# A change to a kernel

A Trainium2 kernel in raw Bass. Each change is traced through the code before it is run; then its result is given, and at the end why.

## The inputs

From the reference program:

~~~python
kernel_name = 'mk_seq_preln_d2_jaxref_r8_e4fa82'
~~~

The reference program's inputs, by name, type and shape:

~~~text
L0_attn_x: float32 [2, 1024, 256]
L0_attn_norm_w: float32 [256]
L0_attn_norm_b: float32 [256]
L0_attn_x_proj_w: float32 [256, 256]
L0_attn_dt_proj_w: float32 [256, 128]
L0_attn_dt_proj_b: float32 [256]
L0_attn_A_log: float32 [256, 64]
L0_attn_D_param: float32 [256]
L0_attn_out_proj_w: float32 [256, 256]
L0_ffn_Wg: float32 [256, 8]
L0_ffn_w1: float32 [8, 256, 1024]
L0_ffn_w2: float32 [8, 1024, 256]
L1_attn_Wq: float32 [256, 256]
L1_attn_bq: float32 [256]
L1_attn_Wk: float32 [256, 256]
L1_attn_bk: float32 [256]
L1_attn_Wv: float32 [256, 256]
L1_attn_bv: float32 [256]
L1_attn_Wo: float32 [256, 256]
L1_attn_bo: float32 [256]
L1_ffn_w_gate: float32 [1024, 256]
L1_ffn_w_up: float32 [1024, 256]
L1_ffn_w_down: float32 [256, 1024]
~~~

## The kernel

This version passes the check below. Parts that the changes do not touch are left out, as marked.

~~~python
from contextlib import ExitStack
from math import gcd
import numpy as np
import concourse.bass as bass
from concourse import mybir
P = 128
F32 = mybir.dt.float32
BF16 = mybir.dt.bfloat16
U32 = mybir.dt.uint32
ALU = mybir.AluOpType
ACT = mybir.ActivationFunctionType
AX = mybir.AxisListType
BATCH, SEQ, D = 2, 1024, 256
TOK = BATCH * SEQ
TILES = TOK // P
DH = D // P
RANK, STATE, CSPAN = 128, 64, 64
EXPERTS, FF = 8, 1024
CAP = -(-5 * TOK * 2 // (4 * EXPERTS))
SLOTS = EXPERTS * CAP
# ... lines 21 to 28 stand in the diff
        self.q, self.met = q, {}
    def wait_ge(self, sem, value):
        if value > self.met.get(id(sem), 0):
            self.q.wait_ge(sem, value)
            self.met[id(sem)] = value
class Tally:
    def __init__(self, sem):
        self.sem, self.n = sem, 0
    def up(self, by=1):
        self.n += by
        return by
class Kit:
    def __init__(self, nc, ctx):
        self.nc, self.ctx, self.named = nc, ctx, {}
        self.pe, self.act, self.dve = Queue(nc.tensor), Queue(nc.scalar), Queue(nc.vector)
        self.pool, self.sp = Queue(nc.gpsimd), Queue(nc.sync)
        psum = ctx.enter_context(nc.psum_tensor("psum", [P, 8 * 512], F32))
        self.psum = psum
        self.banks = [psum[:, 512 * i:512 * (i + 1)] for i in range(8)]
        self.products = [0] * 8
        self.dve_own = Tally(self.sem("dve_own"))
        self.act_own = Tally(self.sem("act_own"))
    def sem(self, name):
        if name not in self.named:
            self.named[name] = self.ctx.enter_context(self.nc.semaphore("s_" + name))
        return self.named[name]
    def sb(self, name, shape, dt=F32, ctx=None):
        return (ctx or self.ctx).enter_context(self.nc.sbuf_tensor(name, shape, dt))
    def dram(self, name, shape, dt=F32):
        return self.nc.dram_tensor(name, shape, dt).ap()
class BankTable:
    def __init__(self, k, banks, keys):
        self.of, count = {}, k.products
# ... lines 62 to 65 left out
        self.full = [k.sem(f"full{b}") for b in range(banks)]
        self.evac = [k.sem(f"evac{b}") for b in range(banks)]
        self.banks = k.banks
# ... lines 69 to 83 left out
T = 64
CHUNKS = TOK // T
CPB = SEQ // T
G = 16
GROUPS = P // G
ROWG = 4
RCH = P // ROWG
LAG = 2
# ... lines 92 to 97 left out
def build(nc, a, out):
    with ExitStack() as ctx:
        k = Kit(nc, ctx)
        sem = k.sem
        s = dict(parts_d=k.dram("parts_d", [NP, DH, P, TOK], BF16),
# ... lines 103 to 106 left out
                 ident=k.sb("ident", [P, P]), eps=k.sb("eps", [P, 1]),
                 slots=k.sb("slots", [P, 2, TILES], U32), shared=k.sb("shared", [P, P * P // 2]),
# ... lines 109 to 113 left out
        k.pool.q.memset(s["one"][:, :], 1.0).then_inc(sem("ones"), 1)
        with ExitStack() as scan_ctx:
            sb = lambda name, shape, dt=F32: k.sb(name, shape, dt, scan_ctx)
            s |= dict(cmat=sb("cmat", [P, BATCH, CSPAN]), cstat=sb("cstat", [P, CSPAN, 32]),
                      rows=sb("rows", [P, 2, RCH, T], BF16), zero=sb("zero", [P, DX]),
                      xdiag=sb("xdiag", [P, 2, BLKS, S // 2, P, 2], BF16), bstat=sb("bstat", [P, 2, BLKS, P], BF16),
# ... lines 120 to 126 stand in the diff
           ("sum", 1), ("turn", 2), ("split", 1), ("project", 2), ("scale", 3), ("softplus", 2),
           ("sum", 2), ("turn", 3), ("split", 2), ("project", 3), ("softplus", 3), ("sum", 3), ("split", 3))
def prepare_products():
    for step, blk in PREPARE:
        if step == "turn":
# ... lines 132 to 139 left out
def load_rows(k, s, c):
# ... lines 141 to 144 left out
    for at in range(S):
        k.sp.q.dma_start(s["xdiag"][NP * DH * at:NP * DH * (at + 1), buf, :, at // 2].rearrange("r b d e -> r b (d e)"),
                         x_src[at]).then_inc(ld, 16)
    for dh in range(DH):
# ... lines 149 to 157 left out
def prepare(k, a, s):
    pe, act, dve, pool, sp, sem = k.pe, k.act, k.dve, k.pool, k.sp, k.sem
    ident = s["ident"]
    with ExitStack() as ctx:
        sb = lambda name, shape, dt=F32: k.sb(name, shape, dt, ctx)
# ... lines 163 to 168 left out
        for n in range(2):
            dt_parts.append(sb(f"dt_parts{n}", [P, 3, DH, 512], BF16))
            x_parts.append(sb(f"x_parts{n}", [P, 3, 8 * D + 2], BF16))
            if n == 0:
# ... lines 173 to 178 left out
                mom = sb("mom", [P, TILES, 2])
# ... lines 180 to 185 left out
        stats = sb("stats", [P, TILES, 6])
        sd = sb("sd", [P, 2, TILES])
        rstd = sb("rstd", [P, 2, TILES])
# ... lines 189 to 272 left out
        def on_act():
# ... lines 274 to 285 left out
            act.wait_ge(sem("ones"), 1)
# ... lines 287 to 290 left out
                act.q.activation(sd[:, 0, t], mom[:, t, 1], ACT.Sqrt, bias=s["eps"][:, 0:1]).then_inc(sem("p_sd"), 1)
                act.wait_ge(sem("p_var"), n + 1)
                act.q.activation(sd[:, 1, t], var[:, t], ACT.Sqrt, bias=s["eps"][:, 0:1]).then_inc(sem("p_sd"), 1)
            def turn(blk):
# ... lines 295 to 359 left out
        def on_dve():
            own = k.dve_own
            def settle():
                dve.wait_ge(own.sem, own.n)
# ... lines 364 to 404 left out
            def turn(blk):
# ... lines 406 to 476 left out
        def on_pe():
            pe.wait_ge(sem("consts"), 32)
            pe.wait_ge(sem("w_first"), 48)
            def turn(blk):
# ... lines 481 to 540 left out
TOTAL = CHUNKS * GROUPS
NB = 3
NR = 4
HS = 5
ZEROS = 4
CT = P // T
# ... lines 547 to 569 stand in the diff
    def stamp(name, *args):
        nonlocal z, open_z
        if name in Z_WRITE:
            open_z = True
            return (name, *args, z)
# ... lines 575 to 580 stand in the diff
            blk, steps = routing[0]
            if ending and any(name in Z_WRITE for name, *args in steps[0]):
                return
            for name, *args in steps.pop(0):
                yield stamp(name, blk, *args)
            if not steps:
                routing.pop(0)
    def finish(i, what):
        nonlocal ending
        if what == "yT":
# ... lines 591 to 605 stand in the diff
            if hand_on:
                while open_z:
                    yield from advance()
                yield stamp("first", c)
            yield ("stream", gi)
# ... lines 611 to 614 left out
        for _ in range(1 if c < CHUNKS - 2 else 3):
# ... lines 616 to 620 left out
        for at, what in TILE_END:
# ... lines 622 to 628 left out
        if gi == 2 * GROUPS + 2:
            yield ("load_epilogue", 1)
        if j == GROUPS // 2 and 4 <= c < 4 + 2 * ZEROS:
            yield ("zero_slots", c - 4)
        if gi == TOTAL - 1:
# ... lines 634 to 639 stand in the diff
    with ExitStack() as ctx:
# ... lines 641 to 649 stand in the diff
        u0 = sb("u0", [P, 2, P + 32])
        w_out = sb("w_out", [P, DH, D])
        skip = sb("skip_c", [P, 2, DH, P])
# ... lines 653 to 670 stand in the diff
        bank_y, bank_z = k.banks[6], k.banks[7]
        schedule = list(scan_schedule())
        x1_at = {c: z + 1 for kind, *x in schedule if kind == "resid" for c, z in (x,)}
        u0_at = {c: z + 1 for kind, *x in schedule if kind == "first_out" for c, z in (x,)}
        n_carried = lambda gi: gi + 1 - GROUPS * (gi // (GROUPS * CPB) + 1)
        half_slot = lambda c, half: (2 * c + half) % HS
        first_d = lambda j, half: 64 * (j // 4) + 32 * half + 8 * (j % 4)
        weights = ((w_out, "w_out", "w_out"),
                   (wg, "w_gate8", "route_w"),
                   (tri_f, "c_tri", "route_w"),
                   (erow, "c_erow", "route_w"),
# ... lines 682 to 687 stand in the diff
                if i >= 2:
                    sp.wait_ge(sem("projected"), i - 1)
                    sp.wait_ge(sem("z_free"), x1_at[i - 2])
# ... lines 691 to 694 left out
            for kind, *x in schedule:
                if kind == "load_parts":
                    c = x[0]
                    sp.wait_ge(sem("inputs"), GROUPS * (c - 1))
# ... lines 699 to 704 left out
                elif kind == "resid":
                    c = x[0]
                    sp.wait_ge(sem("z_free"), x1_at[c])
                    sp.q.dma_start(s["x1_d"][c * P:(c + 1) * P, :], x1o[:, c % NR, :]).then_inc(sem(f"x1_st{c % NR}"), 16)
                elif kind == "load_epilogue":
                    load_epilogue(x[0])
                elif kind == "load_weights":
                    for tile, name, done in weights:
                        sp.q.dma_start(tile[:, :, :], a[name]).then_inc(sem(done), 16)
# ... lines 714 to 725 left out
                elif kind == "load_experts":
                    sp.wait_ge(sem("inputs"), TOTAL)
                    for e in range(2):
                        for w, name in zip(expert_weights(s["shared"]), ("w1", "w2")):
# ... lines 730 to 735 stand in the diff
                pe.wait_ge(sem(f"rows_ld{c % 2}"), ROWS_LD * (c // 2 + 1))
                if gi:
                    pe.wait_ge(sem("exp"), 2 * gi)
# ... lines 739 to 745 left out
            def stream(gi):
# ... lines 747 to 753 left out
                if gi >= 2:
                    pe.wait_ge(sem("scan"), gi - 1)
# ... lines 756 to 762 left out
            def y(c, js):
                if js[0] == 0:
                    pe.wait_ge(sem("scan"), GROUPS * (c + 1))
                    if c >= CT:
                        pe.wait_ge(sem("y_out"), c // CT)
                    pe.wait_ge(sem("c_placed"), c // CPB + 1)
                first, last = sorted((half_slot(c, 0), half_slot(c, 1)))
# ... lines 770 to 778 left out
            def project_out(c, dh, z):
                if dh == 0:
                    pe.wait_ge(sem(f"skip_ld{c % 2}"), 16 * (c // 2 + 1))
                    pe.wait_ge(sem("w_out"), 16)
                    pe.wait_ge(sem("z_free"), z)
                pe.q.matmul(bank_z[:, 0:256], y_t[:, dh, :], w_out[:, dh, :], start=dh == 0, stop=False)
                ins = pe.q.matmul(bank_z[:, 0:256], skip[:, c % 2, dh, :], w_out[:, dh, :], start=False, stop=dh == 1)
# ... lines 786 to 792 stand in the diff
                elif kind == "y":
                    y(*x)
                elif kind == "first":
# ... lines 796 to 798 left out
                    pe.wait_ge(sem("z_free"), z)
                    pe.q.matmul(bank_z[:, 384:512], bstat[0:n, c % 2, 0, :], xdiag[0:n, c % 2, 0, 0, :, 0], start=True, stop=True
                                ).then_inc(sem("first"), 1)
                elif kind == "yT":
                    c, z = x
                    pe.wait_ge(sem("y_out"), c + 1)
                    pe.wait_ge(sem("z_free"), z)
                    for th in range(2):
                        ins = pe.q.transpose(bank_z[:, th * P:(th + 1) * P], y_sb[:, th, :], ident[:, :])
                    ins.then_inc(sem("yT"), 1)
# ... lines 809 to 812 left out
                elif kind == "tr":
                    blk, i, z = x
                    at = ROUTED[blk][0] % NR
                    pe.wait_ge(normed.sem, blk + 1)
                    pe.wait_ge(sem("route_w"), 64)
                    pe.wait_ge(sem("z_free"), z)
# ... lines 819 to 842 stand in the diff
                for half in range(2):
                    e = 2 * gi + half
                    act.wait_ge(sem("prod"), gi + 1)
                    if gi >= NB:
                        act.wait_ge(sem("scan"), gi - NB + 1)
                    act.q.activation(decay[:, gi % NB, 8 * half:8 * half + 8, :], per_d(bank_a[half]), ACT.Exp
                                     ).then_inc(sem("exp"), 1)
                if gi:
                    hand_on(gi - 1)
            def hand_on(gi):
                if gi // GROUPS % CPB:
                    act.wait_ge(sem("inputs"), gi + 1)
                    act.wait_ge(sem("carry_made"), 2 * n_carried(gi))
                    act.q.copy(per_d(bank_in[gi % 2])[:, :, 0], carry[:, gi % NB, :]).then_inc(sem("handed_on"), 1)
# ... lines 857 to 866 left out
            sds, exps, tiles, firsts = Tally(sem("r_mom")), Tally(sem("r_sub")), Tally(sem("r_xT")), Tally(sem("first"))
            for kind, *x in schedule:
# ... lines 869 to 873 left out
                elif kind == "first_out":
# ... lines 875 to 877 left out
                    if c >= 2:
                        act.wait_ge(sem("carry_made"), 2 * n_carried(GROUPS * (c - 1) - 1))
                    act.q.copy(u0[:, c % 2, 0:P], bank_z[:, 384:512]).then_inc(sem("z_free"), 1)
                elif kind == "y":
                    c, js = x
                    if js[0] == 0 and c % CPB == 0:
                        place_c(c // CPB)
                elif kind == "y_out":
                    i = x[0]
                    act.wait_ge(sem("y"), CT * (i + 1))
                    if i:
                        act.wait_ge(sem("yT"), i)
                    for th in range(CT):
                        for half in range(2):
                            at = half_slot(CT * i + th, half) > half_slot(CT * i + th, 1 - half)
# ... lines 893 to 895 left out
                    ins.then_inc(sem("y_out"), 1)
                elif kind == "yt":
                    c, z = x
                    act.wait_ge(sem("yT"), c + 1)
                    if c:
                        act.wait_ge(sem("projected"), c)
                    yts = bank_z[:, 0:256].rearrange("p (th t j) -> p th t j", th=2, j=2)
                    act.q.copy(y_t[:, 0, :].rearrange("p (th t) -> p th t", th=2), yts[:, :, :, 0])
# ... lines 904 to 922 stand in the diff
                dve.wait_ge(own.sem, own.n)
            def stream(gi):
                if gi >= LAG:
                    scan(gi - LAG)
            def scan(gi):
# ... lines 928 to 932 left out
                if gi in (GROUPS, 2 * GROUPS):
                    dve.wait_ge(sem(f"parts_st{gi // GROUPS - 1}"), 2 * PARTS_ST)
                    dve.wait_ge(sem(f"x_st{gi // GROUPS - 1}"), 2 * X_ST - (X_LAST if gi > GROUPS else 0))
# ... lines 936 to 943 left out
                dve.q.tensor_tensor_scan(
                    out=h[:, half_slot(c, half), ch:ch + G, :].rearrange("p d t -> p (d t)"),
                    data0=decay[:, gi % NB, :, :].rearrange("p d t -> p (d t)"), data1=bank_in[gi % 2],
                    initial=0.0, op0=ALU.mult, op1=ALU.add).then_inc(sem("scan"), 1)
            def done(ins):
# ... lines 949 to 955 stand in the diff
                    continue
                if kind == "scan":
                    scan(*x)
                    continue
                if kind == "resid":
# ... lines 961 to 963 left out
                    if c >= NR:
                        dve.wait_ge(sem(f"x1_st{c % NR}"), 16 * (c // NR))
                    dve.wait_ge(sem("r_normed"), n_normed)
                    dve.q.tensor_tensor(x1o[:, c % NR, :], bank_z[:, 0:256], xres[:, c % 2, :], ALU.add
                                        ).then_inc(sem("z_free"), 1)
# ... lines 969 to 1100 stand in the diff
                    gi = x[0]
                    if gi == GROUPS * CPB // 4:
                        pool.wait_ge(sem("route_w"), 64)
                        pool.q.tensor_copy(tri[:, :, :], tri_f[:, :, :]).then_inc(sem("tri"), 1)
                    c, j = divmod(gi, GROUPS)
                    first = decay[:, gi % NB, :, 0]
                    pool.wait_ge(sem("exp"), 2 * gi + 2)
                    if c % CPB:
                        n, whole = n_carried(gi), carry[:, gi % NB, :]
                        half, ch = divmod(G * j, P // 2)
                        pool.wait_ge(sem("scan"), gi - GROUPS + 1)
# ... lines 1112 to 1115 left out
                        pool.wait_ge(sem("z_free"), u0_at[c])
# ... lines 1117 to 1119 left out
                        pool.q.tensor_tensor(whole.rearrange("p (h i) -> p h i", h=2), whole.rearrange("p (h i) -> p h i", h=2), own,
                                             ALU.add).then_inc(sem("carry_made"), 1)
                        pool.wait_ge(sem("carry_made"), 2 * n)
                    pool.q.memset(first, 0.0).then_inc(sem("carried"), 1)
                elif kind == "scatter":
# ... lines 1125 to 1131 stand in the diff
                    ).then_inc(sem("scattered"), 16)
            pool.wait_ge(sem("scattered"), 32 * TILES)
        on_sp()
# ... lines 1135 to 1142 left out
def experts(k, a, s, ctx, later):
    pe, act, dve, pool, sp, sem = k.pe, k.act, k.dve, k.pool, k.sp, k.sem
    sb = lambda name, shape, dt=F32: k.sb(name, shape, dt, ctx)
# ... lines 1146 to 1148 left out
    gate = sb("gate", [P, EXPERTS, ST])
    to_f, to = sb("to_f", [P, EXPERTS, ST]), sb("to", [P, EXPERTS, ST], U32)
# ... lines 1151 to 1154 left out
    ident = s["ident"]
# ... lines 1156 to 1168 left out
    def on_pe():
        def transposes(e):
            pe.wait_ge(sem(f"xd_ld{e % 2}"), 16 * (e // 2 + 1))
            for key in t_keys(e):
                _, _, dh, first, n = key
# ... lines 1174 to 1178 left out
        def up(e):
            weights_here(pe, e, "w1")
            for key in t_keys(e):
                pe.wait_ge(*table.is_evac(key))
            for key in u_keys(e):
                _, _, f, c = key
                pe.wait_ge(*table.is_free(key))
                for dh in range(DH):
                    ins = pe.q.matmul(table.bank(key)[:, 0:half_cap], w1[:, e % 2, dh, f * P:(f + 1) * P],
                                      xdt[:, e % 2, dh, c * half_cap:(c + 1) * half_cap], start=dh == 0, stop=dh == 1)
                ins.then_inc(*table.fulls(key))
# ... lines 1190 to 1206 left out
    def place(key):
        e = key[1]
        if key[0] == "t":
            _, _, dh, first, n = key
            return xdt[:, e % 2, dh, first * P:(first + n) * P], n * P
        if key[0] == "u":
            _, _, f, c = key
# ... lines 1214 to 1216 left out
        kind, e = key[0], key[1]
# ... lines 1218 to 1239 left out
    def on_dve():
        own = k.dve_own
        def done(ins):
            ins.then_inc(own.sem, own.up())
            dve.wait_ge(own.sem, own.n)
        def slot_info(e):
# ... lines 1246 to 1252 left out
            dve.q.tensor_tensor(gate[:, e, :], gate[:, e, :], col(GATE), ALU.add).then_inc(sem("slot_info"), 1)
# ... lines 1254 to 1302 left out
def rest(k, a, out, s):
    with ExitStack() as keep:
        sb = lambda name, shape, dt=F32: k.sb(name, shape, dt, keep)
# ... lines 1306 to 1311 left out
        def later():
            k.sp.q.dma_start(x1[:, :, :], s["x1_d"].rearrange("(i p) d -> p i d", p=P)).then_inc(k.sem("x1_ld"), 16)
            for name, tile in wts.items():
# ... lines 1315 to 1321 stand in the diff
BLOCKS = TILES // NT
PER_SEQ = TILES // BATCH
SECOND = [("ready", 0), ("tr", ("a", 0)), ("ready", 1),
          ("qkv", 0), ("tr", ("a", 1)), ("ready", 2), ("qkv", 1), ("bias", 0), ("bias", 1), ("heads", 0),
          ("tr", ("a", 2)), ("attend", 0), ("qkv", 2), ("ready", 3), ("attend", 1), ("ao", 0), ("tr", ("a", 3)),
# ... lines 1327 to 1348 left out
def second_layer(k, s, ctx, x1, wts, out):
    pe, act, dve, pool, sp, sem = k.pe, k.act, k.dve, k.pool, k.sp, k.sem
    sb = lambda name, shape, dt=F32: k.sb(name, shape, dt, ctx)
    ident, eps = s["ident"], s["eps"]
# ... lines 1353 to 1355 left out
    xl = sb("xl", [P, 2, NT, D])
    xt = sb("xt", [P, 2, DH, 512])
# ... lines 1358 to 1363 left out
    at = sb("at", [P, 2, 2, 512])
# ... lines 1365 to 1367 left out
    stats, mom = sb("l2_stats", [P, 2, TILES, 6]), sb("l2_mom", [P, 2, TILES, 2])
    sd, rstd = sb("l2_sd", [P, 2, TILES]), sb("l2_rstd", [P, 2, TILES])
    warm = sb("warm", [P, 1])
# ... lines 1371 to 1377 left out
    def placed(q):
        for i in range(2):
            q.wait_ge(sem(f"eo_st{i}"), 16 * ST * (EXPERTS // 2))
# ... lines 1381 to 1389 left out
    def on_dve():
# ... lines 1391 to 1394 left out
        def combine(blk):
            flat = lambda v: v.rearrange("p n d -> p (n d)")
            tiles = slice(NT * blk, NT * (blk + 1))
# ... lines 1398 to 1403 left out
        def norm(key):
            w, blk, no = int(key[0] == "m"), key[1], norm_no[key]
            tiles = tiles_of(blk)
# ... lines 1407 to 1511 left out
    def on_act():
# ... lines 1513 to 1515 left out
        def norm(key):
# ... lines 1517 to 1529 left out
        for step, x in SECOND:
# ... lines 1531 to 1536 left out
            elif step == "qkv":
                for hh in range(2):
                    key = ("q", x, hh)
                    act.wait_ge(*table.is_full(key))
                    act.q.activation(qt[:, hh, 512 * x:512 * (x + 1)], table.bank(key)[:, :], ACT.Relu,
                                     bias=s["bq"][:, hh:hh + 1]).then_inc(*table.evacs(key))
# ... lines 1543 to 1644 left out
    def on_sp():
        placed(sp)
        for blk in range(BLOCKS):
            if blk >= 2:
                sp.wait_ge(sem("x2"), NT * (blk - 1))
            for j in range(2):
                at = TOK * j + 512 * blk
                sp.q.dma_start(got[:, blk % 2, j, :, :], s["picked_d"][at:at + 512, :].rearrange("(n p) d -> p n d", p=P)
                               ).then_inc(sem(f"got{blk % 2}"), 16)
        for blk in range(BLOCKS):
# ... lines 1655 to 1667 left out
def lay_out(v):
# ... lines 1669 to 1673 left out
    proj = np.concatenate([dt_w, b_w, b_w, c_w, c_w])
# ... lines 1675 to 1718 left out
~~~

## The check

Each version is built for the chip and then run in the instruction-level simulator with its race detector on. The run must end, and the outputs must be finite and agree with the reference within bounds. A version can fail by a data race, a semaphore race, a deadlock, NaN or inf, wrong values, a read of memory that it has not written, or a refusal by the build. The simulator fills memory that was never written with NaN and refuses most reads of bytes that still belong to an earlier tile. The race detector takes semaphore waits and drains, with what follows from them, as order. Queue order serves between TensorE's matmuls and transposes, except in the row-tile case below; on another engine it does not order a compute instruction's write after an earlier compute instruction's read, whatever the distance. It also counts as data races, when nothing orders them, two engines on one PSUM bank and 32-partition quadrant, reads included; two matmuls from different row tiles of one tiling mode into one bank and quadrant; and two Pool instructions in which different Q7 cores both read or both write the same 16 partitions, the cores being counted from each operand's start partition. A wait on an engine's compute instruction covers its earlier compute instructions. Most reads of SBUF or PSUM bytes last written under another tensor's name are refused, padding included.

## Change 1, to the kernel above

~~~diff
--- before.py
+++ after.py
@@ -21,8 +21,8 @@
 ST = CAP // P
 FT = FF // P
 HEADS, DK = 16, 16
-TOKEN, TOP, GATE = D, D + 1, D + 2
-DX = D + 4
+TOKEN, TOP, GATE = D, D + 1, D + 3
+DX = D + 5
 EPS = 1e-5
 class Queue:
     def __init__(self, q):
@@ -120,7 +120,6 @@
                       astat=s["shared"][:, :].bitcast(BF16).rearrange("p (c m) -> p c m", m=P))
             prepare(k, a, s)
             selective_scan(k, a, s)
-            nc.all_engine_barrier()
         rest(k, a, out, s)
 PREPARE = (("moments", (0,)), ("scale", 0), ("turn", 0), ("moments", (1, 2, 3)), ("project", 0), ("scale", 1), ("softplus", 0),
            ("sum", 0), ("turn", 1), ("split", 0), ("project", 1), ("scale", 2), ("softplus", 1),
@@ -547,23 +546,21 @@
 Y_STEPS = ((0, 1, 2, 3), (), (4, 5, 6, 7), (), (8, 9, 10, 11), (), (12, 13, 14, 15))
 TILE_END = ((0, "y_out"), (2, "yT"), (3, "yt"), (4, "proj"), (4, "proj2"), (6, "resid"))
 ROUTED = ((0, 4), (4, 4), (8, 4), (12, 3), (15, 1))
+NORM = ("stats", "aggr", "sd", "rstd", "norm")
+CHOOSE = ("logit", "top", "index", "sub", "exp", "float", "hot", "ind")
+WEIGH = ("sum", "inv", "gate")
+SETTLE = ("pick", "where", "kept", "slot")
 def router_steps(blk):
     n = ROUTED[blk][1]
-    yield from ([("stats",)], [("aggr",)], [("sd",)], [], [("rstd",)], [("norm",)])
+    yield from ([(name,)] for name in NORM)
     for i in range(n):
-        yield ([("logit", i - 1)] if i else []) + [("tr", i)]
+        yield ([("mm", i - 1)] if i else []) + [("tr", i)]
         yield [("xt", i)]
-        yield [("mm", i)]
-    yield [("logit", n - 1)]
-    for name in ("max", "sub", "exp", "sum", "inv", "prob", "top", "index", "float", "hot", "ind", "rank", "place",
-                 "cum", "carry", "add", "kept", "base"):
-        yield [(name,)]
-    for j in range(2):
-        for name in ("pick", "where", "keep", "keeps", "gate", "slot"):
-            yield [(name, j)]
+    yield [("mm_last", n - 1)]
+    yield from ([(name,)] for name in (*CHOOSE, "rank", *WEIGH, *SETTLE, "count"))
     for i in range(n):
         yield [("scatter", i, j) for j in range(2)]
-Z_WRITE = {"tr": "xt", "mm": "logit", "rank": "place", "yT": "yt", "proj": "resid", "first": "first_out"}
+Z_WRITE = {"tr": "xt", "mm_last": "logit", "rank": "pick", "yT": "yt", "proj": "resid", "first": "first_out"}
 Z_DONE = {v: x for x, v in Z_WRITE.items()}
 def scan_schedule():
     routing, z, open_z, ending = [], 0, False, False
@@ -575,6 +572,8 @@
         if name in Z_DONE:
             open_z, z = False, z + 1
             return (name, *args, z - 1)
+        if name in ("mm", "proj2"):
+            return (name, *args, z)
         return (name, *args)
     def advance():
         if routing:
@@ -591,15 +590,15 @@
             while open_z:
                 yield from advance()
             ending = True
-        yield ("proj2", i, z) if what == "proj2" else stamp(what, i)
+        yield stamp(what, i)
         if what == "resid":
             ending = False
             if i + 2 < TILES:
                 yield ("load_epilogue", i + 2)
-            for b, (first, n) in enumerate(ROUTED):
+            for b, (first, n) in enumerate(ROUTED[:-2]):
                 if i == first + n - 1:
                     routing.append((b, list(router_steps(b))))
-    for gi in range(TOTAL + GROUPS + LAG + len(TILE_END)):
+    for gi in range(TOTAL + LAG):
         c, j = divmod(gi, GROUPS)
         if gi < TOTAL:
             hand_on = j == 0 and c % CPB
@@ -634,6 +633,30 @@
             yield ("load_experts",)
     while routing:
         yield from advance()
+    b3, b4 = len(ROUTED) - 2, len(ROUTED) - 1
+    early = [[("turn", b3), ("turned", b3)], [], []]
+    yield from ((name, b3) for name in NORM)
+    for js in (js for js in Y_STEPS if js):
+        yield ("y", CHUNKS - 1, js)
+        if js[-1] > 4:
+            yield from early.pop(0)
+    scores = [("score", b3, i) for i in range(ROUTED[b3][1])]
+    for _, what in TILE_END:
+        yield stamp(what, TILES - 1)
+        if what in ("y_out", "yT", "proj2"):
+            yield scores.pop(0)
+    yield from ((name, b4) for name in NORM)
+    yield from (("turn", b4), ("turned", b4), ("score", b4, 0))
+    yield from ((name, b3) for name in CHOOSE)
+    yield ("rank", b3)
+    yield from ((name, b4) for name in CHOOSE[:-1])
+    yield from ((name, b3) for name in WEIGH)
+    yield from ((name, b3) for name in (*SETTLE, "count"))
+    yield from (("scatter", b3, i, j) for i in range(ROUTED[b3][1]) for j in range(2))
+    yield (CHOOSE[-1], b4)
+    yield ("rank", b4)
+    yield from ((name, b4) for name in (*WEIGH, *SETTLE))
+    yield from (("scatter", b4, i, j) for i in range(ROUTED[b4][1]) for j in range(2))
 def selective_scan(k, a, s):
     pe, act, dve, pool, sp, sem = k.pe, k.act, k.dve, k.pool, k.sp, k.sem
     ident, eps, slots = s["ident"], s["eps"], s["slots"]
@@ -641,9 +664,9 @@
         sb = lambda name, shape, dt=F32: k.sb(name, shape, dt, ctx)
         h = sb("h", [P, HS, P // 2, T])
         x1o, xl = sb("x1o", [P, NR, D]), sb("r_xl", [P, NR, DX])
-        logit_, prob_, oh0_, oh1_, place_, kept_, tmp_, cum_, cs_, top_ = (
-            sb("r_" + n, [P, NR, EXPERTS]) for n in ("logit", "prob", "oh0", "oh1", "place", "kept", "tmp", "cum", "cs", "top"))
-        xt = sb("r_xt", [P, DH, P])
+        logit_, top_, less_, prob_ = (sb("r_" + n, [P, NR, EXPERTS]) for n in ("logit", "top", "less", "prob"))
+        hot_, own_ = sb("r_hot", [P, NR, 2, EXPERTS]), sb("r_own", [P, NR, 2, EXPERTS])
+        xt = sb("r_xt", [P, NR, DH, P])
         tri_f, tri = sb("r_tri_f", [P, 2, P]), sb("r_tri", [P, 2, P], BF16)
         decay = sb("decay", [P, NB, G, T])
         carry = sb("carry", [P, NB, G])
@@ -653,18 +676,17 @@
         xres = sb("xres", [P, 2, D])
         y_sb = sb("y_sb", [P, 2, P])
         y_t = sb("y_t", [P, DH, P])
-        e3 = [P, NR, EXPERTS]
         wg = sb("r_wg", [P, DH, EXPERTS])
         erow = sb("r_erow", [P, 2, EXPERTS])
         token = sb("r_token", [P, 1, TILES])
         stats, mom = sb("r_stats", [P, NR, 6]), sb("r_mom", [P, NR, 2])
         sd, rstd = sb("r_sd", [P, NR]), sb("r_rstd", [P, NR])
-        ind_ = sb("r_ind", e3, BF16)
-        top_i = sb("r_top_i", e3, U32)
-        top_f = sb("r_top_f", [P, NR, 2])
-        red_ = sb("r_red", [P, 3, NR])
-        ones = sb("r_ones", [P, NR])
-        before = sb("r_before", [P, EXPERTS])
+        warm = sb("r_warm", [P, 1])
+        ind_ = sb("r_ind", [P, NR, EXPERTS], BF16)
+        top_i = sb("r_top_i", [P, NR, EXPERTS], U32)
+        total, inv = sb("r_total", [P, NR]), sb("r_inv", [P, NR])
+        share_, where_, kept_, over_, at_ = (sb("r_" + n, [P, NR, 2]) for n in ("share", "where", "kept", "over", "at"))
+        here, before = sb("r_here", [P, EXPERTS]), sb("r_before", [P, EXPERTS], BF16)
         rows, xdiag, bstat, x_flat = s["rows"], s["xdiag"], s["bstat"], a["x"].rearrange("b s d -> (b s) d")
         bank_a = [k.banks[0], k.banks[1]]
         bank_in = [k.psum[:, 1024:2048], k.psum[:, 2048:3072]]
@@ -682,6 +704,11 @@
                    (token, "c_token", "route_w"))
         per_d = lambda bank: bank.rearrange("p (d t) -> p d t", t=T)
         flat = lambda t: t.rearrange("p i e -> p (i e)")
+        ends = {len(ROUTED) - 2: (3, 5), len(ROUTED) - 1: (4, 1)}
+        logits_at = lambda blk: k.banks[ends[blk][0]][:, 0:NR * EXPERTS] if blk in ends else bank_z[:, 320:320 + NR * EXPERTS]
+        ranks_at = lambda blk: k.banks[ends[blk][1]][:, 0:NR * EXPERTS] if blk in ends else bank_z[:, 256:256 + NR * EXPERTS]
+        turn_bank = lambda blk, i: k.banks[2 if blk == len(ROUTED) - 1 else i // 2][:, 256 * (i % 2):256 * (i % 2) + 256]
+        xt_at = lambda blk, i: NR - 1 if blk == len(ROUTED) - 1 else i
         def on_sp():
             def load_epilogue(i):
                 sp.wait_ge(sem(f"spill{i // 4 % 2}"), SPILL * (i // 8 + 1))
@@ -730,6 +757,7 @@
                             sp.q.dma_start(w[:, e], a[name][e]).then_inc(sem(f"w_expert{e}"), 16)
             for i in range(NR):
                 sp.wait_ge(sem(f"x1_st{i}"), 16 * (TILES // NR))
+            sp.wait_ge(sem("scattered"), 32 * TILES)
         def on_pe():
             def decays(gi):
                 c, j = divmod(gi, GROUPS)
@@ -786,7 +814,6 @@
                 if dh == 1:
                     ins.then_inc(sem("projected"), 1)
             normed = Tally(sem("r_normed"))
-            inds = Tally(sem("r_ind"))
             for kind, *x in schedule:
                 if kind == "stream":
                     stream(*x)
@@ -819,24 +846,43 @@
                     for dh in range(DH):
                         ins = pe.q.transpose(bank_z[:, dh * P:(dh + 1) * P], xl[:, at + i, dh * P:(dh + 1) * P], ident[:, :])
                     ins.then_inc(sem("r_xT"), 1)
-                elif kind == "mm":
-                    blk, i, z = x
-                    pe.wait_ge(sem("z_free"), z)
+                elif kind == "turn":
+                    blk = x[0]
+                    at = ROUTED[blk][0] % NR
+                    pe.wait_ge(sem("exp"), 2 * TOTAL)
+                    pe.wait_ge(sem("scan"), TOTAL)
+                    pe.wait_ge(normed.sem, blk + 1)
+                    for i in range(ROUTED[blk][1]):
+                        for dh in range(DH):
+                            ins = pe.q.transpose(turn_bank(blk, i)[:, dh * P:(dh + 1) * P],
+                                                 xl[:, at + i, dh * P:(dh + 1) * P], ident[:, :])
+                    ins.then_inc(sem("r_turn"), 1)
+                elif kind in ("mm", "mm_last", "score"):
+                    blk, i = x[0:2]
+                    if kind == "score":
+                        pe.wait_ge(sem("r_turned"), blk - len(ROUTED) + 3)
+                    else:
+                        pe.wait_ge(sem("z_free"), x[2])
                     for dh in range(DH):
-                        ins = pe.q.matmul(bank_z[:, 256:256 + EXPERTS], xt[:, dh, :], wg[:, dh, :],
-                                          start=dh == 0, stop=dh == 1)
-                    ins.then_inc(sem("r_logit"), 1)
+                        ins = pe.q.matmul(logits_at(blk)[:, EXPERTS * i:EXPERTS * (i + 1)], xt[:, xt_at(blk, i), dh, :],
+                                          wg[:, dh, :], start=dh == 0, stop=dh == 1)
+                    if i == ROUTED[blk][1] - 1:
+                        ins.then_inc(sem("r_logit"), 1)
                 elif kind == "rank":
-                    blk, z = x
-                    n3 = ROUTED[blk][1] * EXPERTS
-                    inds.up()
-                    pe.wait_ge(inds.sem, inds.n)
+                    blk, (first, n) = x[0], ROUTED[x[0]]
+                    at = first % NR
+                    if blk not in ends:
+                        pe.wait_ge(sem("z_free"), x[1])
+                    pe.wait_ge(sem("r_ind"), blk + 1)
                     pe.wait_ge(sem("tri"), 1)
-                    pe.wait_ge(sem("z_free"), z)
-                    ind = flat(ind_[:, 0:ROUTED[blk][1], :])
-                    pe.q.matmul(bank_z[:, 256:256 + n3], tri[:, 0, :], ind, start=True, stop=True)
-                    pe.q.matmul(bank_z[:, 320:320 + n3], tri[:, 1, :], ind, start=True, stop=True
-                                ).then_inc(sem("r_rank"), 1)
+                    pe.wait_ge(sem("r_count"), blk)
+                    ranks = ranks_at(blk)[:, 0:n * EXPERTS]
+                    pe.q.matmul(ranks, tri[:, 0, :], flat(ind_[:, at:at + n, :]), start=True, stop=False)
+                    for i in range(n - 1):
+                        pe.q.matmul(ranks[:, EXPERTS * (i + 1):], tri[:, 1, :],
+                                    ind_[:, at + i, :].unsqueeze(1).broadcast_to([P, n - 1 - i, EXPERTS]), start=False, stop=False)
+                    pe.q.matmul(ranks, tri[:, 1, :], before[:, :].unsqueeze(1).broadcast_to([P, n, EXPERTS]),
+                                start=False, stop=True).then_inc(sem("r_rank"), 1)
         def on_act():
             wait_prepared(k, act)
             def stream(gi):
@@ -904,19 +950,29 @@
                     act.q.copy(y_t[:, 1, :].rearrange("p (th t) -> p th t", th=2), yts[:, :, :, 1]
                                ).then_inc(sem("z_free"), 1)
                 elif kind == "sd":
-                    n = ROUTED[x[0]][1]
+                    first, n = ROUTED[x[0]]
+                    at = first % NR
                     sds.up()
                     act.wait_ge(sds.sem, sds.n)
-                    act.q.activation(sd[:, 0:n], mom[:, 0:n, 1], ACT.Sqrt, bias=eps[:, 0:1]).then_inc(sem("r_sd"), 1)
+                    act.q.activation(sd[:, at:at + n], mom[:, at:at + n, 1], ACT.Sqrt, bias=eps[:, 0:1]).then_inc(sem("r_sd"), 1)
+                    if x[0] == len(ROUTED) - 1:
+                        act.q.activation(warm[:, :], eps[:, 0:1], ACT.Exp)
                 elif kind == "xt":
                     tiles.up()
                     act.wait_ge(tiles.sem, tiles.n)
-                    act.q.copy(xt[:, :, :].rearrange("p h t -> p (h t)"), bank_z[:, 0:2 * P]).then_inc(sem("z_free"), 1)
+                    act.q.copy(xt[:, x[1], :, :].rearrange("p h t -> p (h t)"), bank_z[:, 0:2 * P]).then_inc(sem("z_free"), 1)
+                elif kind == "turned":
+                    blk = x[0]
+                    act.wait_ge(sem("r_turn"), blk - len(ROUTED) + 3)
+                    for i in range(ROUTED[blk][1]):
+                        ins = act.q.copy(xt[:, xt_at(blk, i), :, :].rearrange("p h t -> p (h t)"), turn_bank(blk, i))
+                    ins.then_inc(sem("r_turned"), 1)
                 elif kind == "exp":
-                    n = ROUTED[x[0]][1]
+                    first, n = ROUTED[x[0]]
+                    at = first % NR
                     exps.up()
                     act.wait_ge(exps.sem, exps.n)
-                    act.q.activation(prob_[:, 0:n, :], logit_[:, 0:n, :], ACT.Exp).then_inc(sem("r_exp"), 1)
+                    act.q.activation(prob_[:, at:at + n, :], less_[:, at:at + n, :], ACT.Exp).then_inc(sem("r_exp"), 1)
         def on_dve():
             own = k.dve_own
             def settle():
@@ -949,7 +1005,6 @@
                 ins.then_inc(own.sem, own.up())
             wait_prepared(k, dve)
             n_normed = 0
-            logits, ranks, sds, exps = (Tally(sem(n)) for n in ("r_logit", "r_rank", "r_sd", "r_exp"))
             for kind, *x in schedule:
                 if kind == "stream":
                     stream(*x)
@@ -969,132 +1024,115 @@
                     continue
                 if kind in ("y", "y_out", "yT", "yt", "proj", "load_parts", "load_epilogue", "load_experts",
                             "load_weights", "zero_slots", "proj2", "first",
-                            "first_out"):
+                            "first_out", "tr", "xt", "mm", "mm_last", "turn", "turned", "score", "sd", "exp", "rank", "scatter"):
                     continue
                 blk, args = x[0], x[1:]
                 first, n = ROUTED[blk]
-                at, n3, b3 = first % NR, n * EXPERTS, [P, n, EXPERTS]
-                logit, prob, place, kept, tmp, cum, cs, top = (
-                    v[:, 0:n, :] for v in (logit_, prob_, place_, kept_, tmp_, cum_, cs_, top_))
-                hots = (oh0_[:, 0:n, :], oh1_[:, 0:n, :])
-                red, ind, tiles = red_[:, :, 0:n], ind_[:, 0:n, :], slice(first, first + n)
-                per_tile = lambda v: v.unsqueeze(2).broadcast_to(b3)
-                per_expert = lambda v: v.unsqueeze(1).broadcast_to(b3)
+                at, n3, tiles = first % NR, n * EXPERTS, slice(first, first + n)
+                logit, less, prob, top, hot, own_place, ind = (
+                    v[:, at:at + n] for v in (logit_, less_, prob_, top_, hot_, own_, ind_))
+                share, where, kept, over, slot_at = (v[:, at:at + n, :] for v in (share_, where_, kept_, over_, at_))
+                chosen, b4 = xl[:, at:at + n, TOP:TOP + 2], [P, n, 2, EXPERTS]
                 if kind == "stats":
                     dve.wait_ge(sem("z_free"), x1_at[first + n - 1])
                     for i in range(n):
-                        ins = dve.q.bn_stats(stats[:, i, :], x1o[:, at + i, :])
+                        ins = dve.q.bn_stats(stats[:, at + i, :], x1o[:, at + i, :])
                     done(ins)
                 elif kind == "aggr":
                     settle()
                     for i in range(n):
-                        ins = dve.q.bn_aggr(mom[:, i, :], stats[:, i, :])
+                        ins = dve.q.bn_aggr(mom[:, at + i, :], stats[:, at + i, :])
                     ins.then_inc(sem("r_mom"), 1)
                 elif kind == "rstd":
-                    sds.up()
-                    dve.wait_ge(sds.sem, sds.n)
-                    done(dve.q.reciprocal(rstd[:, 0:n], sd[:, 0:n]))
+                    dve.wait_ge(sem("r_sd"), blk + 1)
+                    done(dve.q.reciprocal(rstd[:, at:at + n], sd[:, at:at + n]))
                 elif kind == "norm":
                     settle()
                     dve.wait_ge(sem("r_mom"), blk + 1)
                     if blk and at == 0:
                         dve.wait_ge(sem("scattered"), 32 * first)
                     for i in range(n):
-                        ins = dve.q.tensor_scalar(xl[:, at + i, 0:D], x1o[:, at + i, :], mom[:, i, 0:1], rstd[:, i:i + 1],
+                        ins = dve.q.tensor_scalar(xl[:, at + i, 0:D], x1o[:, at + i, :], mom[:, at + i, 0:1], rstd[:, at + i:at + i + 1],
                                                   ALU.subtract, ALU.mult)
                     ins.then_inc(sem("r_normed"), 1)
                     dve.wait_ge(sem("route_w"), 64)
                     dve.q.tensor_copy(xl[:, at:at + n, TOKEN], token[:, 0, tiles])
                     n_normed += 1
                 elif kind == "logit":
-                    logits.up()
-                    dve.wait_ge(logits.sem, logits.n)
-                    dve.q.tensor_copy(logit[:, args[0], :], bank_z[:, 256:256 + EXPERTS]).then_inc(sem("z_free"), 1)
-                    z_logit = args[1] + 1
-                elif kind == "max":
-                    dve.wait_ge(sem("z_free"), z_logit)
+                    dve.wait_ge(sem("r_logit"), blk + 1)
+                    ins = dve.q.tensor_copy(flat(logit), logits_at(blk)[:, 0:n3])
+                    if blk in ends:
+                        done(ins)
+                    else:
+                        ins.then_inc(sem("z_free"), 1)
+                        z_logit = args[-1] + 1
+                elif kind == "top":
+                    if blk in ends:
+                        settle()
+                    else:
+                        dve.wait_ge(sem("z_free"), z_logit)
                     dve.wait_ge(sem("tri"), 1)
-                    done(dve.q.tensor_reduce(red[:, 0, :], logit[:, :, :], AX.X, ALU.max))
-                elif kind == "sub":
-                    settle()
-                    dve.q.tensor_tensor(logit[:, :, :], logit[:, :, :], per_tile(red[:, 0, :]), ALU.subtract
-                                        ).then_inc(sem("r_sub"), 1)
-                elif kind == "sum":
-                    exps.up()
-                    dve.wait_ge(exps.sem, exps.n)
-                    done(dve.q.tensor_reduce(red[:, 1, :], prob[:, :, :], AX.X, ALU.add))
-                elif kind == "inv":
-                    settle()
-                    done(dve.q.reciprocal(red[:, 2, :], red[:, 1, :]))
-                elif kind == "prob":
-                    settle()
-                    done(dve.q.tensor_tensor(prob[:, :, :], prob[:, :, :], per_tile(red[:, 2, :]), ALU.mult))
-                elif kind == "top":
-                    settle()
                     for i in range(n):
-                        ins = dve.q.max(top[:, i, :], prob[:, i, :])
+                        ins = dve.q.max(top[:, i, :], logit[:, i, :])
                     done(ins)
                 elif kind == "index":
                     settle()
                     for i in range(n):
-                        ins = dve.q.max_index(top_i[:, i, :], top[:, i, :], prob[:, i, :])
+                        ins = dve.q.max_index(top_i[:, at + i, :], top[:, i, :], logit[:, i, :])
                     done(ins)
+                elif kind == "sub":
+                    dve.q.tensor_tensor(less, top, top[:, :, 0:1].broadcast_to([P, n, EXPERTS]), ALU.subtract
+                                        ).then_inc(sem("r_sub"), 1)
                 elif kind == "float":
                     settle()
-                    dve.q.tensor_copy(xl[:, at:at + n, TOP], top_i[:, 0:n, 0])
-                    done(dve.q.tensor_copy(top_f[:, 0:n, :], top_i[:, 0:n, 0:2]))
+                    done(dve.q.tensor_copy(chosen, top_i[:, at:at + n, 0:2]))
                 elif kind == "hot":
                     settle()
-                    for j in range(2):
-                        ins = dve.q.tensor_tensor(hots[j], per_expert(erow[:, 0, :]), per_tile(top_f[:, 0:n, j]), ALU.is_equal)
-                    done(ins)
+                    done(dve.q.tensor_tensor(hot, erow[:, 0, :].unsqueeze(1).unsqueeze(1).broadcast_to(b4),
+                                             chosen.unsqueeze(3).broadcast_to(b4), ALU.is_equal))
                 elif kind == "ind":
                     settle()
-                    dve.q.tensor_tensor(ind[:, :, :], hots[0], hots[1], ALU.add).then_inc(sem("r_ind"), 1)
-                elif kind == "place":
-                    ranks.up()
-                    dve.wait_ge(ranks.sem, ranks.n)
-                    dve.q.tensor_copy(flat(cs), bank_z[:, 320:320 + n3])
-                    dve.q.tensor_copy(flat(place), bank_z[:, 256:256 + n3]).then_inc(sem("z_free"), 1)
-                    z_place = args[0] + 1
-                elif kind == "cum":
-                    dve.wait_ge(sem("z_free"), z_place)
-                    for e in range(EXPERTS):
-                        ins = dve.q.tensor_tensor_scan(out=cum[:, :, e], data0=ones[:, 0:n], data1=cs[:, :, e],
-                                                       initial=before[:, e:e + 1], op0=ALU.mult, op1=ALU.add)
-                    done(ins)
-                elif kind == "carry":
+                    dve.q.tensor_tensor(ind, hot[:, :, 0, :], hot[:, :, 1, :], ALU.add).then_inc(sem("r_ind"), 1)
+                elif kind == "sum":
+                    dve.wait_ge(sem("r_exp"), blk + 1)
+                    done(dve.q.tensor_reduce(total[:, at:at + n], prob, AX.X, ALU.add))
+                elif kind == "inv":
                     settle()
-                    dve.q.tensor_copy(before[:, :], cum[:, n - 1, :])
-                    done(dve.q.tensor_tensor(tmp[:, :, :], cum[:, :, :], cs[:, :, :], ALU.subtract))
-                elif kind == "add":
+                    done(dve.q.reciprocal(inv[:, at:at + n], total[:, at:at + n]))
+                elif kind == "gate":
                     settle()
-                    done(dve.q.tensor_tensor(place[:, :, :], place[:, :, :], tmp[:, :, :], ALU.add))
+                    done(dve.q.tensor_tensor(share, prob[:, :, 0:2], inv[:, at:at + n].unsqueeze(2).broadcast_to([P, n, 2]), ALU.mult))
+                elif kind == "pick":
+                    dve.wait_ge(sem("r_rank"), blk + 1)
+                    ranks = ranks_at(blk)[:, 0:n3].rearrange("p (i e) -> p i e", e=EXPERTS)
+                    ins = dve.q.tensor_tensor(own_place, hot, ranks.unsqueeze(2).broadcast_to(b4), ALU.mult)
+                    if blk in ends:
+                        done(ins)
+                    else:
+                        ins.then_inc(sem("z_free"), 1)
+                        z_pick = args[0] + 1
+                elif kind == "where":
+                    if blk in ends:
+                        settle()
+                    else:
+                        dve.wait_ge(sem("z_free"), z_pick)
+                    done(dve.q.tensor_reduce(where, own_place, AX.X, ALU.add))
                 elif kind == "kept":
                     settle()
-                    done(dve.q.tensor_scalar(kept[:, :, :], place[:, :, :], float(CAP), None, ALU.is_lt))
-                elif kind == "base":
-                    settle()
-                    done(dve.q.tensor_tensor(place[:, :, :], place[:, :, :], per_expert(erow[:, 1, :]), ALU.add))
-                elif kind in ("pick", "keep"):
-                    settle()
-                    done(dve.q.tensor_tensor(tmp[:, :, :], hots[args[0]], place[:, :, :] if kind == "pick" else kept[:, :, :],
-                                             ALU.mult))
-                elif kind in ("where", "keeps"):
-                    settle()
-                    done(dve.q.tensor_reduce(red[:, int(kind == "keeps"), :], tmp[:, :, :], AX.X, ALU.add))
-                elif kind == "gate":
-                    settle()
-                    dve.q.tensor_tensor(xl[:, at:at + n, GATE + args[0]], top[:, :, args[0]], red[:, 1, :], ALU.mult)
-                    done(dve.q.scalar_tensor_tensor(red[:, 2, :], red[:, 0, :], float(-SLOTS), red[:, 1, :], ALU.add,
-                                                    ALU.mult))
+                    dve.q.tensor_scalar(kept, where, float(CAP), None, ALU.is_lt)
+                    dve.q.tensor_scalar(over, where, float(CAP), float(SLOTS), ALU.is_ge, ALU.mult)
+                    done(dve.q.scalar_tensor_tensor(slot_at, chosen, float(CAP), where, ALU.mult, ALU.add))
                 elif kind == "slot":
                     settle()
-                    dve.q.tensor_scalar(slots[:, args[0], tiles], red[:, 2, :], float(SLOTS), None, ALU.add
+                    dve.q.tensor_tensor(xl[:, at:at + n, GATE:GATE + 2], share, kept, ALU.mult)
+                    dve.q.tensor_tensor(slots[:, :, tiles].rearrange("p j t -> p t j"), slot_at, over, ALU.add
                                         ).then_inc(sem("r_slot"), 1)
+                elif kind == "count":
+                    done(dve.q.tensor_reduce(here[:, :], ind.rearrange("p i e -> p e i"), AX.X, ALU.add))
+                    settle()
+                    dve.q.tensor_tensor(before[:, :], before[:, :], here[:, :], ALU.add).then_inc(sem("r_count"), 1)
         def on_pool():
             wait_prepared(k, pool)
-            pool.q.memset(ones[:, :], 1.0)
             pool.q.memset(before[:, :], 0.0)
             for kind, *x in schedule:
                 if kind == "stream":
@@ -1125,7 +1163,7 @@
                     blk, i, j = x
                     first, t = ROUTED[blk][0], ROUTED[blk][0] + i
                     pool.wait_ge(sem("zeros"), 16 * ZEROS)
-                    pool.wait_ge(sem("r_slot"), 2 * blk + 2)
+                    pool.wait_ge(sem("r_slot"), blk + 1)
                     pool.q.indirect_dma_start(
                         out=s["disp_d"], out_offset=bass.IndirectOffsetOnAxis(ap=slots[:, j, t:t + 1], axis=0),
                         in_=xl[:, first % NR + i, :], in_offset=None, bounds_check=SLOTS - 1, oob_is_err=False
@@ -1315,7 +1353,6 @@
                 k.sp.q.dma_start(tile[tuple(slice(None) for _ in tile.shape)], a[name]).then_inc(k.sem("w_rest"), 16)
         with ExitStack() as ctx:
             experts(k, a, s, ctx, later)
-            k.nc.all_engine_barrier()
         with ExitStack() as ctx:
             second_layer(k, s, ctx, x1, wts, out)
 NT = 4
~~~

### Trace

1. Hunks in order.
- `GATE = D + 3`, `DX = D + 5`: row layout of `xl`, `zero`, `disp_d`.
- The barrier between scan and `rest` goes.
- Router steps: per-block logits, renamed steps, `Z_WRITE` with `mm_last` and `pick`; `mm` and `proj2` stamped with z.
- Loop shortened to `TOTAL + LAG`; a hand-written tail covers tile 15 and blocks 3 and 4.
- Buffers: `xt` gets NR slots, `hot_`/`own_` are 4-D, `before` is BF16.
- `ends`, `turn_bank` use banks 0 to 5; SP waits on `scattered`.
- PE `turn`, `score`, new `rank`; ACT `turned`, `warm`; DVE rewritten with `r_count`.
- Pool waits `r_slot >= blk + 1`; the barrier after `experts` goes.

2. Row layout. TOKEN=256, `chosen` = 257:259, gates 259:261, DX=261. `norm` writes 0:256 and 256, `float` writes 257:259, `slot` writes 259:261. Every column the scatter reads is written. `slot_info` uses `col(GATE)`; its other lines are left out.

3. Loop end. TOTAL is 256, so gi runs to 257, and scans 254 and 255 go out at 256 and 257. Is y of chunk 31 emitted twice or never? The placing lines are left out; the old bound is consistent with y starting at TOTAL + LAG = 258, exactly where the tail takes over. `early` has three entries; `js[-1] > 4` holds for 7, 11, 15, so three pops. `scores` has three entries, popped at `y_out`, `yT`, `proj2`. Counts agree.

4. Stamps. `("mm", blk, i, z)` gives `x[2]` = z; `("logit", blk, z)` gives `args[-1] + 1`; `("rank", blk, z)` gives `x[1]`; `xt` has `x[1]` = i. Can an `mm` land between `proj` and `proj2` and clear bits? Every `mm` sits in a step with a `tr`, and `mm_last` is in `Z_WRITE`; `if ending and any(name in Z_WRITE ...)` holds both back.

5. bank_z contents. Logits of tiles 0..3 sit at 320:352 until one copy. `tr`, `yT` and `proj` use 0:256, `first` 384:512, `rank` 256:288. Their `start=True` clears written bits over the bank but, per the Trainium skill's page on PSUM, not data; each logit pair is finished before another start. Collision with a reader: `mm` waits `z_free >= z`, all evacuations so far. The next reader of the bank waits for a later PE instruction. Held.

6. `xt` slots. Block 1 tile 0: ACT waits `r_xT >= 5`; that transpose follows block 0's `mm_last` on PE, so the old read is over. Block 3 takes slots 0..2, block 4 slot 3.

7. Tail banks. `turn` waits `exp >= 512` and `scan >= 256`, so banks 0 to 5 have no remaining reader. Block 3: tiles in banks 0, 0, 1; logits bank 3; ranks bank 5. Block 4: tile bank 2, logits bank 4, ranks bank 1. Bank 1 was read by `turned` 3; rank 4 follows `r_turned >= 2` (through score 4), later on ACT. `r_turn` targets are 3-5+3=1 and 2; likewise `r_turned`. No pair of engines meets in a bank.

8. Rank arithmetic, block 0, n=4: tri[0] over 32 columns with start, then tri[1] with tile 0 into 8:32, tile 1 into 16:32, tile 2 into 24:32, then `before` into all 32. Given tri[:,1] as the old totals operand, this sums earlier tokens. Block 4: n=1, no middle matmuls. `before` holds at most 16 per partition, exact in BF16; both operands are BF16. The broadcast rhs has two free dims against a flat output of equal count; no page forbids it, though the builder's shape check is not visible.

9. `before` order. Pool memsets it before copying `tri`; PE and DVE wait on `tri`. Rank blk waits `r_count >= blk`: 0, 1, 2, 3, 4, and counts come from blocks 0..3. `count` writes after `pick`, which waited `r_rank >= blk + 1`, so PE's read is over. `here` is rewritten only after the next `pick`, whose rank waited on `r_count`.

10. DVE chain. `index` settles the max; `sub` reads `top` after that. `less` sorted minus its maximum, its exp summed over all eight, gives the softmax denominator; `prob[:, :, 0:2]` are the two choices. `kept`, `over`, `slot_at`: the last is `done`, the next settle covers all three. `less` is rewritten only after `sum` waited `r_exp`. `prob` is rewritten by ACT after the next `r_sub`, behind `gate`. Blocks 3 and 4 are interleaved on slots 0..2 and 3, disjoint in every buffer.

11. Operand rules. `pick` has one PSUM input and one SBUF input. `hot` has three free dims per operand, fitting the three-dimensional layout the Trainium skill names for tensor_tensor. Max and max_index work on eight values. Dropped slots are e*CAP + where + SLOTS, at least SLOTS, so above `bounds_check`. Whether a left-out line compares `slots` to SLOTS exactly cannot be seen.

12. `xl` reuse. Norm 3 waits `scattered >= 384`, exactly the scatters of tiles 0..11, as block 3's need `r_slot >= 4`. Slot 3 for block 4 was tile 11, under the same wait. Resid 15 waits `r_normed` 4 before overwriting x1o slot 3.

13. Tail deadlock. PE: y, turn 3, y, score 3/0 (ACT `turned` 3 precedes `y_out`), yT, score 3/1, proj, proj2, score 3/2, turn 4 (needs norm 4, after resid 15), score 4, rank 3, rank 4. ACT: sd 4, warm, turned 4, exp 3, exp 4. DVE: choose 3, choose 4 without `ind`, sum 3 (`r_exp` 4), pick 3 (`r_rank` 4), count 3, ind 4, sum 4, pick 4. Each wait points to something earlier in the list.

14. First barrier. SP now waits `scattered >= 512`. The last scatter follows slot 4 on DVE, which follows `r_exp` 5 (ACT, warm included) and `r_rank` 5 (PE); the x1 stores are waited for. PE's first expert transposes wait `xd_ld`. If those loads go out on SP, whose lines are left out, every reuse is behind this wait.

15. Second barrier. `placed` waits for all `eo_st` stores and SP calls it; it takes a queue argument, so other engines can use it. Whether ACT (with `warm`) and DVE do so is in left-out lines. PSUM banks 0 to 5 pass through `BankTable` with shared `products` and `evac` counts. No fault shows in print.

16. Space. `xt` grows by 3072 bytes, the small tiles shrink by a few hundred; the total cannot be formed.

17. Weighing. No printed line yields a fault. The riskiest new access is reuse of scan memory by `rest` without the barrier, closed by `sp.wait_ge(sem("scattered"), 32 * TILES)`. What remains is an unseen early write in the second layer (a race) or a shape refusal at the broadcast matmul. The forecast is a pass.

Verdict before the run: it passes the check (chance of passing: 73 in 100).

### Result

The version passed the check. It also gave the right result on a Trainium2 chip.

## Why change 1 passed

A near version read memory that it had not written, or went out of bounds:

~~~text
RuntimeError: Attempt to read data for sbuf tensor r_xl (id: 45) accessed memory that's potentially conflicting with
  - b_parts (line 56, 
~~~

From that version to this one (the hunks that bear on the fault; 9 others are left out):

~~~diff
--- before.py
+++ after.py
@@ -23,5 +23,5 @@
 HEADS, DK = 16, 16
 TOKEN, TOP, GATE = D, D + 1, D + 3
-DX = D + 6
+DX = D + 5
 EPS = 1e-5
 class Queue:
~~~

The most delicate spot is the row layout of `xl`. `TOKEN, TOP, GATE = D, D + 1, D + 3` puts the token at column 256, `chosen` at 257 and 258, and the gates at 259 and 260. Five extra columns are written, and `DX = D + 5` makes the row end exactly there, at 261 columns. The scatter's source `in_=xl[:, first % NR + i, :]` sends the whole row, so any column beyond 260 would be read without a writer.

The near version had `DX = D + 6`. Its column 261 is written by none of `norm`, `float` or `slot`, so those bytes still belonged to an earlier tensor. The message names `r_xl` and `b_parts`; it is cut off before any instruction, so the scatter is only the likely reader. The deciding rule comes from the stated check and the message: most reads of SBUF or PSUM bytes last written under another tensor's name are refused, padding included.

The overlapping tail holds because block 3 uses slots 0 to 2 and block 4 slot 3 (`at = first % NR`). For reuse of scan memory without the barrier, the printed guard is `sp.wait_ge(sem("scattered"), 32 * TILES)`; it covers what SP issues afterwards, and the expert loads are in lines left out.

The trace in hindsight. The forecast was right. Step 2 decided it, counting every scattered column as written.
Step 10 is false twice for block 4. "`less` is rewritten only after `sum` waited `r_exp`": block 4's `sub` is issued before block 3's `sum`. `prob` rewritten "behind `gate`": block 4's `exp` needs only its `r_sub`, which precedes block 3's `gate`. The disjoint slots in the same step are what protect both.
Step 16, "shrink by a few hundred": the printed small tiles, `xl` aside, shrink by 140 bytes; the 3072 for `xt` is right.
Steps 3, 8, 14 and 15 rested partly on unseen lines or builder behaviour. The pass settles the `y` handover, the broadcast shapes, space, and both removed barriers.

To carry over. When a change moves fields within a row that a DMA sends whole, list each column's writer and check that the row width ends at the last written column. When two blocks' steps are interleaved, check the buffer slots as well as the waits.
